# A change to a kernel

A Trainium2 kernel in raw Bass. Each change is traced through the code before it is run; then its result is given, and at the end why.

## The inputs

From the reference program:

~~~python
kernel_name = 'mk_flamingo_gated_d1_seqx_r8_8afc83'
~~~

The reference program's inputs, by name, type and shape:

~~~text
x: float32 [32, 56, 128]
ctx_1024: float32 [32, 1500, 128]
g_xattn: float32 [1]
g_ffn: float32 [1]
L0_xattn_Wq: float32 [128, 128]
L0_xattn_bq: float32 [128]
L0_xattn_Wk: float32 [128, 128]
L0_xattn_bk: float32 [128]
L0_xattn_Wv: float32 [128, 128]
L0_xattn_bv: float32 [128]
L0_xattn_Wo: float32 [128, 128]
L0_xattn_bo: float32 [128]
L0_ffn_router_w: float32 [160, 128]
L0_ffn_expert_bias: float32 [160]
L0_ffn_w_gate: float32 [160, 64, 128]
L0_ffn_w_down: float32 [160, 128, 64]
L0_ffn_w_gate_shared: float32 [64, 128]
L0_ffn_w_down_shared: float32 [128, 64]
~~~

## The kernel

This version passes the check below. Parts that the changes do not touch are left out, as marked.

~~~python
import concourse.bass as bass
from concourse import mybir
from contextlib import ExitStack
def flamingo_gated_block(nc, x, ctx, g_xattn, g_ffn, Wq, bq, Wk, bk, Wv, bv, Wo, bo,
                         router_w, expert_bias, w_gate, w_down, w_gate_shared, w_down_shared, out):
    fp32 = mybir.dt.float32
    fp16 = mybir.dt.float16
    bf16 = mybir.dt.bfloat16
    ALU = mybir.AluOpType
    ACT = mybir.ActivationFunctionType
    AX = mybir.AxisListType
    B, T, D = x.shape
    C = ctx.shape[1]
    H = 16
    d = D // H
    E, I, _ = w_gate.shape
# ... lines 17 to 20 left out
    QSCALE = float(d) ** -0.5
    N = B * T
    PT = 2 * T
    NP = B // 2
    HT = H * T
    KT = 12
    KP = C // KT
    NCH = 3
    CK = C // NCH
    TPC = KT // NCH
    MT = HT // 128
    HG = 4
    GC = HT // HG
    VG = 8
    VC = 3 * T
    OC = 4 * T
    PR = 3
    NTC = 4
    TC = N // NTC
    PPC = NP // NTC
    EG = 4
    GE = E // EG
    EP = E // 2
    GP = GE // 2
    WPP = EP // (B // 2)
# ... lines 46 to 48 left out
    DEN_AT, OUT_AT, NEG_AT = 5, 9, KT - 1
    stk = ExitStack()
    with stk:
        def sb(name, shape, dt=fp32):
            return stk.enter_context(nc.sbuf_tensor(name, shape, dt))
        def sem(name):
            return stk.enter_context(nc.semaphore(name))
        ident = sb("ident", [128, 128])
# ... lines 57 to 63 stand in the diff
        w_raw = sb("w_raw", [128, 4, D])
        wqT = sb("wqT", [D, D])
        woT = sb("woT", [D, D])
        wk_hi = sb("wk_hi", [D, D], fp16)
        wk_lo = sb("wk_lo", [D, D], fp16)
        wv_hi = sb("wv_hi", [D, D], fp16)
        wv_lo = sb("wv_lo", [D, D], fp16)
        wo_m = sb("wo_m", [128, 4, D])
        bqc = sb("bqc", [D, 1])
        bqs = sb("bqs", [D, 1])
        bkc = sb("bkc", [D, 1])
        bvc = sb("bvc", [D, 1])
        bv_rep = sb("bv_rep", [D, PT])
        bo_b = sb("bo_b", [PT, D])
        eb_b = sb("eb_b", [PT, E])
        g_raw = sb("g_raw", [PT, 2])
        tg = sb("tg", [PT, 2])
        xt = sb("xt", [PT, NP, D])
        xc = sb("xc", [PT, NP, D])
        stat = sb("stat", [PT, 5, NP])
        xnT = sb("xnT", [D, N])
        q_hi = sb("q_hi", [D, N], fp16)
        q_lo = sb("q_lo", [D, N], fp16)
        q_stk = sb("q_stk", [128, HG, N], fp16)
        ctx_in = sb("ctx_in", [KP, 2, KT, D])
        ctT = sb("ctT", [D, 2, 2, C], fp16)
        kparts = sb("kparts", [D, 2, 2, C], fp16)
        k_stk = sb("k_stk", [128, 2, HG, C], fp16)
        v_sb = sb("v_sb", [KP, 2, KT, VG, 32])
        q_blk = sb("q_blk", [D, 2, H, T], fp16)
        q_st = sb("q_st", [128, 2, HG, HG, T], fp16)
# ... lines 95 to 101 stand in the diff
        w_in = sb("w_in", [128, WPP, 2, 128])
        w_out = sb("w_out", [128, WPP, 4, 128], fp16)
        w_ring = sb("w_ring", [128, WR, 4, 128], fp16)
        sh_raw = sb("sh_raw", [128, 2, D])
        sg = sb("sg", [128, 2, I], fp16)
        sd = sb("sd", [I, 2, D], fp16)
        r_raw = sb("r_raw", [E // 2, 2, D])
        rT = sb("rT", [D, E])
        top = sb("top", [PT, NP, TOP_K])
        wsum = sb("wsum", [PT, 3, NP])
        w_scratch = nc.dram_tensor("w_scratch", [EP, 128, 4, 128], fp16, kind="Internal").ap()
        def flat(ap, pattern, dt=None):
# ... lines 114 to 121 stand in the diff
        rep = c_words[0:PT, 0:NP * E].rearrange("p (n e) -> p n e", e=E)
        comb = flat(v_sb[0:PT, :, :, :, :], "p a b c e -> p (a b c e)")[:, 0:NP * E].rearrange("p (n e) -> p n e", e=E)
        PW = 3 * GE
        parts = flat(k_stk[0:PT, :, :, :], "p a b c -> p (a b c)", bf16)[:, 0:NP * EG * PW]\
            .rearrange("p (n g w) -> p n g w", g=EG, w=PW)
        combT = q_stk[:, :, :].bitcast(bf16)
        h_words = flat(k_stk[:, :, :, :], "p a b c -> p (a b c)", fp32)
        h_f = h_words[:, 0:NTC * TC].rearrange("p (a t) -> p a t", a=NTC)
        t_words = flat(ctT[:, :, :, :], "p a b c -> p (a b c)")
        h_hi = t_words[:, 0:NTC * TC].rearrange("p (a t) -> p a t", a=NTC)
        h_lo = t_words[:, NTC * TC:2 * NTC * TC].rearrange("p (a t) -> p a t", a=NTC)
        bank = [stk.enter_context(nc.psum_tensor(f"bank{i}", [128, 512], fp32)) for i in range(8)]
        ST = [bank[0], bank[1]]
        SM = [bank[2], bank[3]]
# ... lines 136 to 145 stand in the diff
            nrm_done op_done x2_done w_tr w_hi_done w_lo_done
# ... lines 147 to 153 stand in the diff
         nrm_done, op_done, x2_done, w_tr, w_hi_done, w_lo_done,
         xf_cp, xh_cp, xl_cp, lg_mm, lg_biased, prob_done, top_done, comb_done, part_cast, part_rest, parts_done, cb_tr, cb_cp,
         z_done, c_done, s_done, h_done, hh_done, hl_done, dn_done, y_cp, y_tr, fin_done, stored, dve_chain) = \
            [S[name] for name in names]
        ctx_here = [sem(f"ctx_here{i}") for i in range(2)]
        kst_here = [sem(f"kst_here{i}") for i in range(2)]
        row_here = [sem(f"row_here{i}") for i in range(2)]
# ... lines 161 to 168 stand in the diff
        def num(hu):
            return hu[0] * 2 + hu[1]
        def on(step, n):
            return not isinstance(step[0], int) or 0 <= num(step) - n < B
# ... lines 173 to 180 stand in the diff
                body((h, 1))
            for s in range(loop_to, B + 3):
                body((s // 2, s % 2))
        def tile_at(step, k, late):
            j = k - LAG - late
            return (j, back(step, 2), on(step, 2)) if j >= 0 else (j + KT, back(step, 3), on(step, 3))
# ... lines 187 to 191 left out
        out_pairs = out.rearrange("(n b) t c -> (b t) n c", b=2)
        gate_pairs = w_gate.rearrange("(n e) i h -> n (e i) h", e=2)
        down_pairs = w_down.rearrange("(n e) h i -> n h e i", e=2)
# ... lines 195 to 215 stand in the diff
                g, c = (h // 3, h % 3) if h < 12 else (h - 12, 3)
                p0 = 32 * g + (d * c if c < 3 else 0)
                sp.dma_start(wo_m[p0:p0 + d, c, :], woT[d * h:d * h + d, :]).then_inc(wo_rows, 16)
            sp.wait_ge(q_hi_done, NTC)
            sp.wait_ge(q_lo_done, NTC)
            for g in range(HG):
                for r, part in enumerate((q_hi, q_lo, q_hi)):
                    sp.dma_start(q_stk[32 * r:32 * r + 32, g, :], part[32 * g:32 * g + 32, :]).then_inc(q_rows, 16)
            def body(step):
                if on(step, 1):
                    h, u = back(step, 1)
                    b = num((h, u))
                    read, made = (b - 1) * (2 * KT), b * NCH + NCH
                    if not isinstance(h, int):
                        read, made = sp.to_reg(read), sp.to_reg(made)
                    until(sp, st_done, read)
                    sp.wait_ge(k_lo_done, made)
                    for g in range(HG):
# ... lines 234 to 236 left out
                if on(step, -1) and not (isinstance(step[0], int) and num(step) < 1):
                    h, u = back(step, -1)
                    b = num((h, u))
                    sp.wait_ge(t_done, (b - 1) * NCH)
                    sp.dma_start(ctx_in[:, u, :, :], ctx[bass.ds(b, 1)].rearrange("a (p j) c -> p (a j) c", j=KT))\
                      .then_inc(ctx_here[u], 16)
                if on(step, 1):
                    u = back(step, 1)[1]
                    b = num(back(step, 1))
                    sp.wait_ge(qst_made, b + 1)
                    sp.wait_ge(neg_copied, b + 1)
# ... lines 248 to 250 left out
            for i in range(WPP):
                sp.wait_ge(w_stored[i], 16 * (B // 2))
            for n in range(WR):
                sp.dma_start(w_ring[:, n, :, :], w_scratch[n]).then_inc(ring_here[n], 16)
            with sp.Fori(1, EP // WR) as i:
                for q in range(WR):
                    sp.wait_ge(dn_done, i * (WR * NTC) + (q - WR + 2) * NTC)
                    sp.dma_start(w_ring[:, q, :, :], w_scratch[bass.ds(i * WR + q, 1)].rearrange("a p b c -> p (a b) c"))\
                      .then_inc(ring_here[q], 16)
            for c in range(NTC):
                sp.wait_ge(fin_done, c + 1)
                for b in range(2):
                    sp.dma_start(out.rearrange("(n b) t c -> b t n c", b=2)[b, :, c * PPC:(c + 1) * PPC, :],
                                 xc[b * T:(b + 1) * T, c * PPC:(c + 1) * PPC, :]).then_inc(stored, 16)
            sp.wait_ge(stored, 16 * 2 * NTC)
        @block.gpsimd
        def _(pool):
            made = [0]
            def const(ins):
                made[0] += 1
# ... lines 271 to 301 stand in the diff
                    until(pool, w_tr, h * WPP + (i + 1 - WPP))
                    pool.dma_start(w_in[:, i, 0, :], gate_pairs[bass.ds(h * WPP + i, 1)].rearrange("a p c -> p (a c)"))\
                        .then_inc(w_here[i], 16)
                    pool.dma_start(w_in[:, i, 1, :].rearrange("p (e c) -> p e c", e=2),
                                   down_pairs[bass.ds(h * WPP + i, 1)].rearrange("a h e c -> h (a e) c"))\
                        .then_inc(w_here[i], 16)
            def store_pair(step):
                for _, i in PREP_AT[step[1]]:
                    h = step[0]
                    pool.wait_ge(w_hi_done, h * WPP + (i + 1))
# ... lines 312 to 320 stand in the diff
                    b = num(step)
                    until(pool, sm_done, (b - 1) * (MT * NCH))
                    pool.tensor_tensor(q_blk[:, u, :, :],
                                       q_hi[:, bass.ds(b * T, T)].unsqueeze(1).to_broadcast([D, H, T]),
                                       head_mask[:, :].unsqueeze(2).to_broadcast([D, H, T]), ALU.mult)\
# ... lines 326 to 329 left out
                    load_pair(back(step, -1))
                if on(step, 1):
                    h, u = back(step, 1)
# ... lines 333 to 351 stand in the diff
                act.wait_ge(ln_var, n)
                act.activation(stat[:, 3, :], stat[:, 2, :], ACT.Sqrt).then_inc(ln_root, 1)
            norm_act(1)
# ... lines 355 to 371 stand in the diff
                    for f in range(2):
                        if there:
                            b = num(bt)
# ... lines 375 to 381 stand in the diff
            def values(bt, bank_v, c):
                u = bt[1]
                b = num(bt)
                act.wait_ge(vp_done, b * NCH + (c + 1))
                if c == 0:
                    until(act, pv_done, (b - 1) * KT)
                src = bank_v[0:KP, :].rearrange("p (j n) -> p j n", n=D)
                act.activation(v_sb[:, u, c * TPC:(c + 1) * TPC, 0:4, 0:3 * d],
                               src[:, :, 0:12 * d].rearrange("p j (g n) -> p j g n", g=4), ACT.Copy)
                act.activation(v_sb[:, u, c * TPC:(c + 1) * TPC, 4:8, 0:d],
                               src[:, :, 12 * d:16 * d].rearrange("p j (g n) -> p j g n", g=4), ACT.Copy)\
                   .then_inc(v_copied, 1)
            def evacuate(step, k):
# ... lines 395 to 398 left out
                if k < 0 and on(step, 2):
# ... lines 400 to 404 left out
                    act.activation(neg_row[:, :], EB[0:MT, 0:64].bitcast(fp16), ACT.Copy).then_inc(neg_copied, 1)
                if k >= 0 and on(step, 0):
# ... lines 407 to 409 left out
                    if k % TPC == 0:
                        act.wait_ge(t_done, b * NCH + (c + 1))
                        act.activation(ctT[:, u, 0, c * CK:(c + 1) * CK], pj(step, "T", c)[:, 0:CK],
                                       ACT.Copy).then_inc(ct_hi, 1)
                    if k % TPC == 2:
                        act.wait_ge(kp_done, b * NCH + (c + 1))
                        if c == 0:
                            until(act, sm_done, (b - 1) * (MT * NCH))
                            if not isinstance(h, int) or h > 0:
                                act.wait_ge(kst_here[u], h * (16 * 3 * HG))
                        act.activation(kparts[:, u, 0, c * CK:(c + 1) * CK], pj(step, "K", c)[:, 0:CK],
                                       ACT.Identity, bias=bkc[:, 0:1]).then_inc(k_hi_done, 1)
                    for at, i in PREP_AT[u]:
                        if at == k:
                            act.wait_ge(w_tr, h * WPP + (i + 1))
                            if not isinstance(h, int) or h > 0:
                                act.wait_ge(w_stored[i], h * 16)
# ... lines 427 to 433 stand in the diff
                act.activation(q_hi[:, c * TC:(c + 1) * TC], bank[c][:, 0:TC], ACT.Copy).then_inc(xh_cp, 1)
            act.wait_ge(lg_biased, 6)
            act.activation(prob, prob, ACT.Sigmoid).then_inc(prob_done, 1)
            for r in range(2):
                act.wait_ge(comb_done if r == 0 else part_rest, 1)
                act.activation(parts[:, :, :, r * GE:(r + 1) * GE], comb.rearrange("p n (g e) -> p n g e", g=EG),
                               ACT.Copy).then_inc(part_cast, 1)
            for n in range(NP):
                act.wait_ge(cb_tr, n + 1)
                act.activation(combT[0:PW, :, n * PT:(n + 1) * PT],
                               bank[4 + n % 4][0:PW, 0:EG * PT // 2].bitcast(bf16).rearrange("p (g t) -> p g t", g=EG),
                               ACT.Copy).then_inc(cb_cp, 1)
            for t in range(NTC):
                act.wait_ge(z_done, t + 1)
                act.activation(h_f[0:I, t, :], ZB[t % 2][0:I, 0:TC], ACT.Silu).then_inc(s_done, 1)
                act.wait_ge(s_done, t + 1)
                act.activation(h_hi[0:I, t, :], h_f[0:I, t, :], ACT.Copy).then_inc(hh_done, 1)
            def silu(n, t, first=False):
# ... lines 452 to 455 left out
                act.activation(s_act[:, t % 2, :], ZB[t % 2][:, 0:TC], ACT.Silu).then_inc(s_done, 1)
            def hi_part(n, t):
                act.wait_ge(h_done, n * NTC + (t + 1))
                act.activation(h_hi[:, t, :], h_f[:, t, :], ACT.Copy).then_inc(hh_done, 1)
# ... lines 460 to 472 left out
            for c in range(NTC):
                act.wait_ge(dn_done, EP * NTC + NTC)
                act.activation(xnT[:, c * TC:(c + 1) * TC], YB[c][:, 0:TC], ACT.Copy).then_inc(y_cp, 1)
        @block.vector
        def _(dve):
            v = nc.vector
            chained = [0]
            def link(ins):
                chained[0] += 1
                ins.then_inc(dve_chain, 1)
                dve.wait_ge(dve_chain, chained[0])
            v.memset(wo_m[:, :, :], 0.0).then_inc(o_cleared, 1)
            v.memset(ones_d[:, :], 1.0).then_inc(o_cleared, 1)
            def norm(n):
                link(v.reduce_sum(stat[:, 0, :], xt[:, :, :], axis=AX.X))
                link(v.tensor_scalar(stat[:, 1, :], stat[:, 0, :], -1.0 / D, None, ALU.mult))
                v.tensor_tensor(xc[:, :, :], xt[:, :, :], stat[:, 1, :].unsqueeze(2).to_broadcast([PT, NP, D]),
                                ALU.add).then_inc(ln_sub, 1)
                dve.wait_ge(ln_sq, n)
                link(v.reduce_sum(stat[:, 0, :], sq, axis=AX.X))
                v.tensor_scalar(stat[:, 2, :], stat[:, 0, :], 1.0 / D, EPS_LN, ALU.mult, ALU.add).then_inc(ln_var, 1)
                dve.wait_ge(ln_root, n)
                link(v.reciprocal(stat[:, 4, :], stat[:, 3, :]))
                v.tensor_tensor(xc[:, :, :], xc[:, :, :], stat[:, 4, :].unsqueeze(2).to_broadcast([PT, NP, D]),
                                ALU.mult).then_inc(ln_done, 1)
            for n, (lo, hi) in enumerate(((wk_lo, wk_hi), (wv_lo, wv_hi))):
                dve.wait_ge(wp_cp, n + 2)
                v.tensor_tensor(lo[:, :], bank[n + 1][:, 0:D], hi[:, :], ALU.subtract).then_inc(wp_lo, 1)
# ... lines 501 to 525 stand in the diff
                    until(dve, neg_made, b)
                dve.wait_ge(sm_done, b * (MT * NCH) + (i + 1))
                v.reduce_max(part_max[:, i // NCH, i % NCH:i % NCH + 1], SM[(back(step, 1)[1] + i) % 2][:, 0:CK],
                             axis=AX.X).then_inc(sm_maxed, 1)
            def body(step):
                for k in range(KT):
# ... lines 532 to 534 left out
                    if on(step, 3) and k == LAG:
                        b = num(back(step, 3))
                        dve.wait_ge(pv_done, b * KT + KT)
# ... lines 538 to 541 left out
                    if on(step, 3) and k - 1 == DEN_AT:
# ... lines 543 to 548 left out
                        v.tensor_tensor(o_nrm[:, :, u, :], o_raw[:, :].rearrange("p (n t) -> p n t", t=T),
                                        o_rec[:, :].rearrange("p (n t) -> p n t", t=T), ALU.mult).then_inc(nrm_done, 1)
# ... lines 551 to 556 left out
            def evacuate(step, k):
                c = k // TPC
                if k >= 0 and on(step, 0):
                    h, u = step
                    b = num(step)
                    if k % TPC == 0:
                        dve.wait_ge(ct_hi, b * NCH + (c + 1))
                        v.tensor_tensor(ctT[:, u, 1, c * CK:(c + 1) * CK], pj(step, "T", c)[:, 0:CK],
                                        ctT[:, u, 0, c * CK:(c + 1) * CK], ALU.subtract).then_inc(ct_lo, 1)
                    if k % TPC == 2:
                        dve.wait_ge(k_hi_done, b * NCH + (c + 1))
                        v.scalar_tensor_tensor(out=kparts[:, u, 1, c * CK:(c + 1) * CK],
                                               in0=pj(step, "K", c)[:, 0:CK], scalar=bkc[:, 0:1],
                                               in1=kparts[:, u, 0, c * CK:(c + 1) * CK],
                                               op0=ALU.add, op1=ALU.subtract).then_inc(k_lo_done, 1)
                    for at, i in PREP_AT[u]:
                        if at == k:
                            dve.wait_ge(w_hi_done, h * WPP + (i + 1))
                            v.tensor_tensor(w_out[:, i, 1:4:2, :], EB[:, 0:256].rearrange("p (a b) -> p a b", a=2),
                                            w_out[:, i, 0:4:2, :], ALU.subtract).then_inc(w_lo_done, 1)
# ... lines 577 to 580 left out
                if on(step, 3) and k == OUT_AT and back(step, 3)[1] == 1:
                    h = back(step, 3)[0]
                    dve.wait_ge(op_done, h + 1)
# ... lines 584 to 590 stand in the diff
                dve.wait_ge(xh_cp, c + 1)
                cols = slice(c * TC, (c + 1) * TC)
                v.tensor_copy(xnT[:, cols], bank[c][:, 0:TC]).then_inc(xf_cp, 1)
                v.tensor_tensor(q_lo[:, cols], bank[c][:, 0:TC], q_hi[:, cols], ALU.subtract).then_inc(xl_cp, 1)
            for q in range(6):
                n = min(3, NP - 3 * q)
                dve.wait_ge(lg_mm, q + 1)
                v.tensor_tensor(prob[:, 3 * q:3 * q + n, :],
                                bank[4 + q % 4][0:PT, 0:n * E].rearrange("p (n e) -> p n e", e=E),
                                eb_b[:, :].unsqueeze(1).to_broadcast([PT, n, E]), ALU.add).then_inc(lg_biased, 1)
            dve.wait_ge(prob_done, 1)
            for n in range(NP):
                v.max(top[:, n, :], prob[:, n, :]).then_inc(top_done, 1)
            for n in range(NP):
                dve.wait_ge(top_done, n + 1)
                v.match_replace(rep[:, n, :], top[:, n, :], prob[:, n, :], -1.0).then_inc(top_done, 1)
            link(v.reduce_sum(wsum[:, 0, :], top[:, :, :], axis=AX.X))
            link(v.tensor_scalar(wsum[:, 1, :], wsum[:, 0, :], EPS_TOPK, None, ALU.add))
            link(v.reciprocal(wsum[:, 2, :], wsum[:, 1, :]))
            dve.wait_ge(top_done, 2 * NP)
            link(v.scalar_tensor_tensor(out=comb, in0=rep, scalar=0.0, in1=prob, op0=ALU.is_lt, op1=ALU.mult))
            link(v.tensor_tensor(comb, comb, wsum[:, 2, :].unsqueeze(2).to_broadcast([PT, NP, E]), ALU.mult))
            v.tensor_scalar(comb, comb, ROUTED_SCALE, None, ALU.mult).then_inc(comb_done, 1)
            g4 = comb.rearrange("p n (g e) -> p n g e", g=EG)
            dve.wait_ge(part_cast, 1)
            v.tensor_tensor(g4, g4, parts[:, :, :, 0:GE], ALU.subtract).then_inc(part_rest, 1)
# ... lines 617 to 619 left out
            for t in range(NTC):
                dve.wait_ge(hh_done, t + 1)
                v.tensor_tensor(h_lo[0:I, t, :], h_f[0:I, t, :], h_hi[0:I, t, :], ALU.subtract).then_inc(hl_done, 1)
            def weigh(n, t, first=False):
# ... lines 624 to 627 left out
                v.tensor_tensor(h_f[:, t, :], CB[t % 2][:, 0:TC], s_act[:, t % 2, :], ALU.mult).then_inc(h_done, 1)
            def lo_part(n, t):
                dve.wait_ge(hh_done, n * NTC + (NTC + t + 1))
                v.tensor_tensor(h_lo[:, t, :], h_f[:, t, :], h_hi[:, t, :], ALU.subtract).then_inc(hl_done, 1)
            def pairs(base, first=False):
                for q in range(WR):
                    for t in range(NTC):
                        weigh(base + q, t)
                        if t:
                            lo_part(base + q, t - 1)
                        elif not (first and q == 0):
                            lo_part(base + (q - 1), NTC - 1)
# ... lines 640 to 643 left out
            for c in range(NTC):
                dve.wait_ge(y_tr, c + 1)
                v.scalar_tensor_tensor(out=xc[:, c * PPC:(c + 1) * PPC, :],
                                       in0=bank[4 + c][0:PT, :].rearrange("p (n c) -> p n c", c=D),
                                       scalar=tg[:, 1:2], in1=xt[:, c * PPC:(c + 1) * PPC, :],
# ... lines 649 to 656 stand in the diff
                for i in range(PPC):
                    last = pe.transpose(bank[c][:, i * PT:(i + 1) * PT], xc[:, c * PPC + i, :], ident[0:PT, 0:PT])
                last.then_inc(xn_tr, 1)
            pe.wait_ge(ln_done, 1)
            pe.wait_ge(wp_cp, 4)
            pe.wait_ge(wp_lo, 2)
            for c in range(NTC):
# ... lines 664 to 685 stand in the diff
                pe.wait_ge(exp_done, b * (2 * KT) + (2 * j + 2))
                if j % TPC == 0:
                    pe.wait_ge(v_copied, b * NCH + (j // TPC + 1))
                if j == 0:
                    until(pe, o_copied, b)
                for g in range(VG):
# ... lines 692 to 698 stand in the diff
                h, u = bt
                b = num(bt)
                if j == 0 and f == 0:
                    pe.wait_ge(kst_here[u], h * (16 * 3 * HG) + 16 * 3 * HG)
                    pe.wait_ge(row_here[u], h * 16 + 16)
# ... lines 704 to 711 stand in the diff
                b = num(back(step, 1))
                m, c = i // NCH, i % NCH
# ... lines 714 to 720 left out
            def body(step):
                for k in range(KT):
# ... lines 723 to 734 left out
                    if on(step, 0):
                        h, u = step
                        b = num(step)
                        if k % TPC == 0:
                            if c == 0:
                                pe.wait_ge(ctx_here[u], h * 16 + 16)
                            until(pe, k_hi_done, b * NCH + c)
                            until(pe, k_lo_done, b * NCH + c)
                            for i in range(TPC):
                                last = pe.transpose(pj(step, "T", c)[:, i * KP:(i + 1) * KP],
                                                    ctx_in[:, u, c * TPC + i, :], ident[0:KP, 0:KP])
                            last.then_inc(t_done, 1)
                        if k % TPC == 2:
                            pe.wait_ge(ct_lo, b * NCH + (c + 1))
                            until(pe, v_copied, (b - 1) * NCH + c)
                            for i, (w, part) in enumerate(((wk_hi, 0), (wk_lo, 0), (wk_hi, 1))):
                                last = pe.matmul(pj(step, "K", c)[:, 0:CK], w[:, :],
                                                 ctT[:, u, part, c * CK:(c + 1) * CK], start=(i == 0), stop=(i == 2))
                            last.then_inc(kp_done, 1)
                    if on(step, 1) and k % TPC == 3:
# ... lines 755 to 761 left out
                        for i in range(TPC):
                            cols = slice((c * TPC + i) * KP, (c * TPC + i + 1) * KP)
                            for n, (part, w) in enumerate(((0, wv_hi), (0, wv_lo), (1, wv_hi))):
                                last = pe.matmul(pj(step, "V", c)[0:KP, i * D:(i + 1) * D], ctT[:, u, part, cols],
                                                 w[:, :], start=(n == 0), stop=(n == 2))
                        last.then_inc(vp_done, 1)
                    if on(step, 0):
                        h, u = step
                        for n, (at, i) in enumerate(PREP_AT[u]):
                            if at == k:
# ... lines 772 to 777 left out
                                for a in range(2):
                                    last = pe.transpose(EB[:, a * 128:(a + 1) * 128], w_in[:, i, a, :], ident[:, :])
                                last.then_inc(w_tr, 1)
                    if on(step, 3) and k == DEN_AT:
# ... lines 782 to 785 left out
                        else:
                            pe.wait_ge(neg_copied, min(num(back(step, 1)), B))
# ... lines 788 to 792 left out
                    if on(step, 3) and k == OUT_AT and back(step, 3)[1] == 1:
# ... lines 794 to 797 left out
                        for n in range(4):
                            last = pe.matmul(EB[0:PT, 0:D], o_nrm[:, n, :, :].rearrange("p a t -> p (a t)"),
                                             wo_m[:, n, :], start=(n == 0), stop=(n == 3))
                        last.then_inc(op_done, 1)
                    if on(step, 1) and k == NEG_AT:
# ... lines 803 to 805 left out
                        if on(step, 3):
                            pe.wait_ge(rec_done, num(back(step, 3)) * 2 + 2)
                            if back(step, 3)[1] == 1:
# ... lines 809 to 815 stand in the diff
            pe.wait_ge(x2_done, NP)
            for q in range(6):
                n = min(3, NP - 3 * q)
# ... lines 819 to 821 left out
                for i in range(n):
                    last = pe.matmul(bank[4 + q % 4][0:PT, i * E:(i + 1) * E],
                                     xnT[:, (3 * q + i) * PT:(3 * q + i + 1) * PT], rT[:, :], start=True, stop=True)
                last.then_inc(lg_mm, 1)
            pe.wait_ge(parts_done, 1)
            for n in range(NP):
                if n >= 4:
                    pe.wait_ge(cb_cp, n - 3)
                out_b = bank[4 + n % 4][0:PW, 0:EG * PT // 2].bitcast(bf16)
                for g in range(EG):
                    last = pe.transpose(out_b[:, g * PT:(g + 1) * PT], parts[:, n, g, :], identb[0:PT, 0:PT])
                last.then_inc(cb_tr, 1)
            pe.wait_ge(cb_cp, NP)
# ... lines 835 to 838 left out
            for t in range(NTC):
                if t >= 2:
                    pe.wait_ge(s_done, t - 1)
                for i, (a, b) in enumerate(hilo):
                    last = pe.matmul(ZB[t % 2][0:I, 0:TC], sg[:, a, :], xparts[b][:, t * TC:(t + 1) * TC],
                                     start=(i == 0), stop=(i == 2))
                last.then_inc(z_done, 1)
            def down(n, t, q, shared=False, end=False):
                pe.wait_ge(hl_done, n * NTC + (NTC + t + 1))
                for i, (a, b) in enumerate(hilo):
                    rows = slice(0, I if shared else 128)
                    w = sd[:, a, :] if shared else w_ring[:, q, 2 + a, :]
                    last = pe.matmul(YB[t][:, 0:TC], w, hparts[b][rows, t, :], start=(shared and i == 0),
                                     stop=(end and i == 2), skip_group_check=True)
                last.then_inc(dn_done, 1)
            def pairs(i, g, first=False):
                for q in range(WR):
                    n = i * WR + q
                    for t in range(NTC):
# ... lines 858 to 862 left out
                        for j, (a, b) in enumerate(hilo):
                            last = pe.matmul(ZB[t % 2][:, 0:TC], w_ring[:, q, a, :], xparts[b][:, t * TC:(t + 1) * TC],
                                             start=(j == 0), stop=(j == 2))
                        last.then_inc(z_done, 1)
# ... lines 867 to 869 left out
                        pe.matmul(CB[t % 2][:, 0:TC], expand[0:PW, :, :].rearrange("p e i -> p (e i)")[:, bass.ds(at, 128)],
                                  combT[0:PW, g, t * TC:(t + 1) * TC], start=True, stop=True).then_inc(c_done, 1)
# ... lines 872 to 877 left out
            for c in range(NTC):
                pe.wait_ge(y_cp, c + 1)
                for i in range(PPC):
                    last = pe.transpose(bank[4 + c][0:PT, i * D:(i + 1) * D],
                                        xnT[:, (c * PPC + i) * PT:(c * PPC + i + 1) * PT], ident[:, :])
                last.then_inc(y_tr, 1)
# ... lines 884 to 905 left out
~~~

## The check

Each version is built for the chip and then run in the instruction-level simulator with its race detector on. The run must end, and the outputs must be finite and agree with the reference within bounds. A version can fail by a data race, a semaphore race, a deadlock, NaN or inf, wrong values, a read of memory that it has not written, or a refusal by the build. The simulator fills memory that was never written with NaN and refuses most reads of bytes that still belong to an earlier tile.

## Change 1, to the kernel above

~~~diff
--- before.py
+++ after.py
@@ -57,7 +57,7 @@
         ident16 = sb("ident16", [128, 128], fp16)
         identb = sb("identb", [128, 128], bf16)
         head_mask = sb("head_mask", [128, H], fp16)
-        stack_mask = sb("stack_mask", [128, HG], fp16)
+        stack_mask = sb("stack_mask", [96, HG], fp16)
         den_pick = sb("den_pick", [128, 128])
         expand = sb("expand", [128, GE, I], bf16)
         ones_d = sb("ones_d", [D, PT])
@@ -95,7 +95,7 @@
         part_max = sb("part_max", [128, MT, NCH])
         neg_max = sb("neg_max", [128, MT], fp16)
         neg_row = sb("neg_row", [MT, 128], fp16)
-        p_exp = sb("p_exp", [KP, PR, HT])
+        p_exp = sb("p_exp", [128, PR, HT])
         o_raw = sb("o_raw", [128, OC])
         o_rec = sb("o_rec", [128, OC])
         o_nrm = sb("o_nrm", [128, 4, 2, T])
@@ -114,8 +114,8 @@
             a = ap.rearrange(pattern)
             return a.bitcast(dt) if dt is not None else a
         k_words = flat(kparts[:, :, :, :], "p a b c -> p (a b c)", fp32)
-        sq = k_words[0:PT, 0:NP * D].rearrange("p (n c) -> p n c", c=D)
-        q_tmp = k_words[:, 0:TC]
+        sq = flat(p_exp[0:PT, :, :], "p a b -> p (a b)")[:, 0:NP * D].rearrange("p (n c) -> p n c", c=D)
+        q_tmp = flat(p_exp[:, :, :], "p a b -> p (a b)")[:, 0:TC]
         s_act = k_words[:, 0:2 * TC].rearrange("p (a t) -> p a t", a=2)
         prob = flat(p_exp[0:PT, :, :], "p a b -> p (a b)")[:, 0:NP * E].rearrange("p (n e) -> p n e", e=E)
         c_words = flat(ctx_in[:, :, :, :], "p a b c -> p (a b c)")
@@ -136,10 +136,11 @@
         OB = bank[4]
         PJ = [bank[5], bank[6]]
         EB = bank[7]
+        SH = bank[4]
         YB = [bank[0], bank[1], bank[2], bank[3]]
         ZB = [bank[4], bank[5]]
         CB = [bank[6], bank[7]]
-        names = """consts small_in x_in wp_tr wp_cp wp_lo ln_sub ln_sq ln_var ln_root ln_done xn_tr xn_cp gates
+        names = """consts weights_in small_in late_in x_in wp_tr wp_cp wp_lo ln_sub ln_sq ln_var ln_root ln_done xn_tr xn_cp bqs_made gates_made bv_made
             q_mm q_hi_done q_lo_done q_rows wo_rows cv_mm pre_done sh_tr sh_cp sh_lo o_cleared
             t_done ct_hi ct_lo kp_done k_hi_done k_lo_done vp_done v_copied qblk_made qst_made
             sm_done sm_maxed neg_made neg_tr neg_copied st_done exp_done pv_done o_copied den_done rec_done
@@ -147,7 +148,7 @@
             xf_cp xh_cp xl_cp lg_mm lg_biased prob_done top_done comb_done part_cast part_rest parts_done cb_tr cb_cp
             z_done c_done s_done h_done hh_done hl_done dn_done y_cp y_tr fin_done stored dve_chain""".split()
         S = {name: sem(name) for name in names}
-        (consts, small_in, x_in, wp_tr, wp_cp, wp_lo, ln_sub, ln_sq, ln_var, ln_root, ln_done, xn_tr, xn_cp, gates,
+        (consts, weights_in, small_in, late_in, x_in, wp_tr, wp_cp, wp_lo, ln_sub, ln_sq, ln_var, ln_root, ln_done, xn_tr, xn_cp, bqs_made, gates_made, bv_made,
          q_mm, q_hi_done, q_lo_done, q_rows, wo_rows, cv_mm, pre_done, sh_tr, sh_cp, sh_lo, o_cleared,
          t_done, ct_hi, ct_lo, kp_done, k_hi_done, k_lo_done, vp_done, v_copied, qblk_made, qst_made,
          sm_done, sm_maxed, neg_made, neg_tr, neg_copied, st_done, exp_done, pv_done, o_copied, den_done, rec_done,
@@ -161,8 +162,8 @@
         w_here = [sem(f"w_here{i}") for i in range(WPP)]
         w_stored = [sem(f"w_stored{i}") for i in range(WPP)]
         ring_here = [sem(f"ring_here{i}") for i in range(WR)]
-        NCONST = 21
-        NSMALL = 14
+        IDENT, MASKS, V_ONES, K_ONES, NCONST = 2, 12, 13, 14, 18
+        NSMALL = 7
         def back(hu, n):
             v = hu[1] - n
             return (hu[0] + v // 2, v % 2)
@@ -173,8 +174,10 @@
         def until(eng, s, value):
             if not isinstance(value, int) or value > 0:
                 eng.wait_ge(s, value)
-        def attention(eng, body, loop_to=B):
+        def attention(eng, body, loop_to=B, before={}):
             for s in range(4):
+                if s in before:
+                    before[s]()
                 body((s // 2, s % 2))
             with eng.Fori(2, loop_to // 2) as h:
                 body((h, 0))
@@ -195,21 +198,21 @@
         block = stk.enter_context(nc.Block())
         @block.sync
         def _(sp):
-            sp.dma_start(xt[0:T, :, :], x.rearrange("(n b) t c -> b t n c", b=2)[0]).then_inc(x_in, 16)
-            sp.dma_start(xt[T:PT, :, :], x.rearrange("(n b) t c -> b t n c", b=2)[1]).then_inc(x_in, 16)
+            for b in range(2):
+                sp.dma_start(xt[b * T:(b + 1) * T, :, :], x.rearrange("(n b) t c -> b t n c", b=2)[b]).then_inc(x_in, 16)
             for n, w in enumerate((Wq, Wk, Wv, Wo)):
-                sp.dma_start(w_raw[:, n, :], w).then_inc(small_in, 16)
+                sp.dma_start(w_raw[:, n, :], w).then_inc(weights_in, 16)
             for dst, src in ((bqc, bq), (bkc, bk), (bvc, bv)):
                 sp.dma_start(dst[:, :], src.rearrange("(p a) -> p a", a=1)).then_inc(small_in, 16)
+            sp.dma_start(ctx_in[:, 0, :, :], ctx[0].rearrange("(p j) c -> p j c", j=KT)).then_inc(ctx_here[0], 16)
             sp.dma_start(bo_b[:, :], row(bo).to_broadcast([PT, D])).then_inc(small_in, 16)
             sp.dma_start(eb_b[:, :], row(expert_bias).to_broadcast([PT, E])).then_inc(small_in, 16)
             for n, g in enumerate((g_xattn, g_ffn)):
                 sp.dma_start(g_raw[:, n:n + 1], row(g).to_broadcast([PT, 1])).then_inc(small_in, 16)
-            sp.dma_start(sh_raw[0:I, 0, :], w_gate_shared).then_inc(small_in, 16)
-            sp.dma_start(sh_raw[:, 1, 0:I], w_down_shared).then_inc(small_in, 16)
-            sp.dma_start(r_raw[:, :, :], router_w.rearrange("(a p) h -> p a h", a=2)).then_inc(small_in, 16)
-            sp.dma_start(ctx_in[:, 0, :, :], ctx[0].rearrange("(p j) c -> p j c", j=KT)).then_inc(ctx_here[0], 16)
             sp.dma_start(ctx_in[:, 1, :, :], ctx[1].rearrange("(p j) c -> p j c", j=KT)).then_inc(ctx_here[1], 16)
+            sp.dma_start(sh_raw[0:I, 0, :], w_gate_shared).then_inc(late_in, 16)
+            sp.dma_start(sh_raw[:, 1, 0:I], w_down_shared).then_inc(late_in, 16)
+            sp.dma_start(r_raw[:, :, :], router_w.rearrange("(a p) h -> p a h", a=2)).then_inc(late_in, 16)
             sp.wait_ge(wp_cp, 4)
             sp.wait_ge(o_cleared, 1)
             for h in range(H):
@@ -271,31 +274,23 @@
                 ins.then_inc(consts, 1)
                 pool.wait_ge(consts, made[0])
             const(pool.memset(ident[:, :], 0.0))
-            const(pool.memset(head_mask[:, :], 1.0))
-            const(pool.memset(den_pick[:, :], 0.0))
-            const(pool.memset(expand[:, :, :], 0.0))
             const(pool.affine_select(out=ident[:, :], in_=ident[:, :], compare_op=ALU.not_equal, fill=1.0,
                                      base=0, pattern=[[-1, 128]], channel_multiplier=1))
+            assert made[0] == IDENT
+            const(pool.memset(head_mask[:, :], 1.0))
             const(pool.affine_select(out=head_mask[:, :], in_=head_mask[:, :], compare_op=ALU.is_ge, fill=0.0,
                                      base=0, pattern=[[-d, H]], channel_multiplier=1))
+            const(pool.affine_select(out=head_mask[:, :], in_=head_mask[:, :], compare_op=ALU.is_ge, fill=0.0,
+                                     base=d - 1, pattern=[[d, H]], channel_multiplier=-1))
+            const(pool.tensor_copy(ident16[:, :], ident[:, :]))
+            const(pool.tensor_copy(identb[:, :], ident[:, :]))
+            for r in range(3):
+                const(pool.tensor_copy(stack_mask[32 * r:32 * r + 32, :], head_mask[32 * r:32 * r + 32, 4 * r:4 * r + 4]))
+            const(pool.memset(den_pick[:, :], 0.0))
             dp = den_pick[:, :].rearrange("p (a b) -> p a b", b=32)
             const(pool.affine_select(out=dp, in_=dp, compare_op=ALU.not_equal, fill=1.0,
                                      base=3 * d, pattern=[[32, 4], [0, 32]], channel_multiplier=-1))
-            const(pool.affine_select(out=head_mask[:, :], in_=head_mask[:, :], compare_op=ALU.is_ge, fill=0.0,
-                                     base=d - 1, pattern=[[d, H]], channel_multiplier=-1))
-            for r in range(3):
-                const(pool.affine_select(out=expand[:, :, :], in_=expand[:, :, :], compare_op=ALU.not_equal,
-                                         fill=1.0, base=GE * r, pattern=[[1, GE], [0, I]], channel_multiplier=-1))
-            const(pool.tensor_copy(ident16[:, :], ident[:, :]))
-            const(pool.tensor_copy(identb[:, :], ident[:, :]))
-            const(pool.memset(stack_mask[96:128, :], 0.0))
-            for r in range(3):
-                const(pool.tensor_copy(stack_mask[32 * r:32 * r + 32, :], head_mask[32 * r:32 * r + 32, 4 * r:4 * r + 4]))
-            const(pool.memset(q_stk[96:128, :, :], 0.0))
-            const(pool.memset(k_stk[96:128, :, :, :], 0.0))
-            const(pool.memset(v_sb[:, :, :, :, :], 1.0))
-            const(pool.memset(k_stk[96:97, :, :, :], 1.0))
-            assert made[0] == NCONST
+            assert made[0] == MASKS
             def load_pair(step):
                 for _, i in PREP_AT[step[1]]:
                     h = step[0]
@@ -312,9 +307,20 @@
                     pool.wait_ge(w_lo_done, h * WPP + (i + 1))
                     pool.dma_start(w_scratch[bass.ds(h * WPP + i, 1)].rearrange("a p b c -> p (a b) c"), w_out[:, i, :, :])\
                         .then_inc(w_stored[i], 16)
+            def ones():
+                const(pool.memset(v_sb[:, :, :, :, :], 1.0))
+                assert made[0] == V_ONES
+                const(pool.memset(k_stk[96:97, :, :, :], 1.0))
+                assert made[0] == K_ONES
+                pool.wait_ge(q_rows, 16 * 3 * HG)
+            def spread():
+                const(pool.memset(expand[:, :, :], 0.0))
+                for r in range(3):
+                    const(pool.affine_select(out=expand[:, :, :], in_=expand[:, :, :], compare_op=ALU.not_equal,
+                                             fill=1.0, base=GE * r, pattern=[[1, GE], [0, I]], channel_multiplier=-1))
+                assert made[0] == NCONST
             load_pair((0, 0))
-            pool.wait_ge(q_rows, 16 * 3 * HG)
-            pool.wait_ge(consts, NCONST)
+            pool.wait_ge(q_hi_done, NTC)
             def body(step):
                 if on(step, 0):
                     h, u = step
@@ -333,19 +339,18 @@
                     b = num((h, u))
                     until(pool, st_done, (b - 1) * (2 * KT))
                     for g in range(HG):
-                        last = pool.tensor_tensor(q_st[:, u, g, :, :],
-                                                  q_stk[:, g, bass.ds(b * T, T)].unsqueeze(1).to_broadcast([128, HG, T]),
-                                                  stack_mask[:, :].unsqueeze(2).to_broadcast([128, HG, T]), ALU.mult)
+                        last = pool.tensor_tensor(q_st[0:96, u, g, :, :],
+                                                  q_stk[0:96, g, bass.ds(b * T, T)].unsqueeze(1).to_broadcast([96, HG, T]),
+                                                  stack_mask[:, :].unsqueeze(2).to_broadcast([96, HG, T]), ALU.mult)
                     last.then_inc(qst_made, 1)
-            attention(pool, body, B - 2)
+            attention(pool, body, B - 2, {1: ones, 2: spread})
         @block.scalar
         def _(act):
             for n, w in enumerate((wqT, wk_hi, wv_hi, woT)):
                 act.wait_ge(wp_tr, n + 1)
                 act.activation(w[:, :], bank[n][:, 0:D], ACT.Copy).then_inc(wp_cp, 1)
             act.wait_ge(small_in, 16 * NSMALL)
-            act.activation(tg[:, :], g_raw[:, :], ACT.Tanh).then_inc(gates, 1)
-            act.activation(bqs[:, :], bqc[:, :], ACT.Copy, scale=QSCALE).then_inc(gates, 1)
+            act.activation(bqs[:, :], bqc[:, :], ACT.Copy, scale=QSCALE).then_inc(bqs_made, 1)
             def norm_act(n):
                 act.wait_ge(ln_sub, n)
                 act.activation(sq, xc[:, :, :], ACT.Square).then_inc(ln_sq, 1)
@@ -355,17 +360,19 @@
             for c in range(NTC):
                 act.wait_ge(xn_tr, c + 1)
                 act.activation(xnT[:, c * TC:(c + 1) * TC], bank[c][:, 0:TC], ACT.Copy).then_inc(xn_cp, 1)
-            act.wait_ge(gates, 2)
+            act.wait_ge(bqs_made, 1)
             for c in range(NTC):
                 act.wait_ge(q_mm, c + 1)
-                act.activation(q_hi[:, c * TC:(c + 1) * TC], bank[4 + c][:, 0:TC], ACT.Identity,
+                act.activation(q_hi[:, c * TC:(c + 1) * TC], bank[c][:, 0:TC], ACT.Identity,
                                bias=bqs[:, 0:1], scale=QSCALE).then_inc(q_hi_done, 1)
-            act.wait_ge(sh_tr, 1)
-            act.activation(sg[:, 0, :], bank[0][:, 0:I], ACT.Copy).then_inc(sh_cp, 1)
-            act.wait_ge(sh_tr, 2)
-            act.activation(sd[:, 0, :], bank[1][0:I, 0:D], ACT.Copy).then_inc(sh_cp, 1)
-            act.wait_ge(sh_tr, 3)
-            act.activation(rT[:, :], bank[2][:, 0:E], ACT.Copy).then_inc(sh_cp, 1)
+            def gates_and_shared():
+                act.activation(tg[:, :], g_raw[:, :], ACT.Tanh).then_inc(gates_made, 1)
+                act.wait_ge(cv_mm, 1)
+                act.wait_ge(sh_tr, 3)
+                act.activation(sg[:, 0, :], SH[:, 0:I], ACT.Copy).then_inc(sh_cp, 1)
+                act.activation(sd[:, 0, :], SH[0:I, I:I + D], ACT.Copy).then_inc(sh_cp, 1)
+                act.activation(rT[:, :], SH[:, I + D:I + D + E], ACT.Copy).then_inc(sh_cp, 1)
+                act.wait_ge(consts, V_ONES)
             def body(step):
                 for k in range(KT):
                     j, bt, there = tile_at(step, k, 0)
@@ -375,7 +382,7 @@
                             act.wait_ge(st_done, b * (2 * KT) + (2 * j + f + 1))
                             if f == 0:
                                 until(act, pv_done, b * KT + (j - PR + 1))
-                            act.activation(p_exp[:, j % PR, f * 448:(f + 1) * 448], ST[f][0:KP, 0:448],
+                            act.activation(p_exp[0:KP, j % PR, f * 448:(f + 1) * 448], ST[f][0:KP, 0:448],
                                            ACT.Exp).then_inc(exp_done, 1)
                         if f == 0:
                             evacuate(step, k - 1)
@@ -427,7 +434,7 @@
                             act.activation(w_out[:, i, 0:4:2, :],
                                            EB[:, 0:256].rearrange("p (a b) -> p a b", a=2),
                                            ACT.Copy).then_inc(w_hi_done, 1)
-            attention(act, body)
+            attention(act, body, B, {1: gates_and_shared})
             norm_act(2)
             for c in range(NTC):
                 act.wait_ge(xn_tr, NTC + c + 1)
@@ -501,25 +508,26 @@
             dve.wait_ge(x_in, 32)
             norm(1)
             dve.wait_ge(small_in, 16 * NSMALL)
-            dve.wait_ge(o_cleared, 2)
-            v.tensor_scalar(bv_rep[:, :], ones_d[:, :], bvc[:, 0:1], None, ALU.mult).then_inc(gates, 1)
-            dve.wait_ge(gates, 2)
+            dve.wait_ge(bqs_made, 1)
             for c in range(NTC):
                 dve.wait_ge(q_hi_done, c + 1)
                 if c:
                     dve.wait_ge(q_lo_done, c)
-                link(v.tensor_scalar(q_tmp, bank[4 + c][:, 0:TC], QSCALE, bqs[:, 0:1], ALU.mult, ALU.add))
+                link(v.tensor_scalar(q_tmp, bank[c][:, 0:TC], QSCALE, bqs[:, 0:1], ALU.mult, ALU.add))
                 v.tensor_tensor(q_lo[:, c * TC:(c + 1) * TC], q_tmp, q_hi[:, c * TC:(c + 1) * TC],
                                 ALU.subtract).then_inc(q_lo_done, 1)
-            dve.wait_ge(cv_mm, 1)
-            link(v.tensor_tensor(bo_b[:, :], bank[3][0:PT, 0:D], bo_b[:, :], ALU.add))
-            link(v.tensor_scalar(bo_b[:, :], bo_b[:, :], tg[:, 0:1], None, ALU.mult))
-            v.tensor_tensor(xt[:, :, :], xt[:, :, :], bo_b[:, :].unsqueeze(1).to_broadcast([PT, NP, D]),
-                            ALU.add).then_inc(pre_done, 1)
-            dve.wait_ge(sh_cp, 2)
-            v.tensor_tensor(sg[:, 1, :], bank[0][:, 0:I], sg[:, 0, :], ALU.subtract).then_inc(sh_lo, 1)
-            v.tensor_tensor(sd[:, 1, :], bank[1][0:I, 0:D], sd[:, 0, :], ALU.subtract).then_inc(sh_lo, 1)
-            dve.wait_ge(consts, NCONST)
+            dve.wait_ge(o_cleared, 2)
+            v.tensor_scalar(bv_rep[:, :], ones_d[:, :], bvc[:, 0:1], None, ALU.mult).then_inc(bv_made, 1)
+            def constant_term():
+                dve.wait_ge(cv_mm, 1)
+                link(v.tensor_tensor(bo_b[:, :], SH[0:PT, I + D + E:I + 2 * D + E], bo_b[:, :], ALU.add))
+                dve.wait_ge(gates_made, 1)
+                link(v.tensor_scalar(bo_b[:, :], bo_b[:, :], tg[:, 0:1], None, ALU.mult))
+                v.tensor_tensor(xt[:, :, :], xt[:, :, :], bo_b[:, :].unsqueeze(1).to_broadcast([PT, NP, D]),
+                                ALU.add).then_inc(pre_done, 1)
+                dve.wait_ge(sh_cp, 2)
+                v.tensor_tensor(sg[:, 1, :], SH[:, 0:I], sg[:, 0, :], ALU.subtract).then_inc(sh_lo, 1)
+                v.tensor_tensor(sd[:, 1, :], SH[0:I, I:I + D], sd[:, 0, :], ALU.subtract).then_inc(sh_lo, 1)
             def maxima(step, i):
                 b = num(back(step, 1))
                 if i == 0:
@@ -584,7 +592,7 @@
                     v.scalar_tensor_tensor(out=xt[:, bass.ds(h, 1), :], in0=EB[0:PT, 0:D].unsqueeze(1),
                                            scalar=tg[:, 0:1], in1=xt[:, bass.ds(h, 1), :],
                                            op0=ALU.mult, op1=ALU.add).then_inc(x2_done, 1)
-            attention(dve, body)
+            attention(dve, body, B, {1: constant_term})
             dve.wait_ge(x2_done, NP)
             norm(2)
             for c in range(NTC):
@@ -649,8 +657,8 @@
                                        op0=ALU.mult, op1=ALU.add).then_inc(fin_done, 1)
         @block.tensor
         def _(pe):
-            pe.wait_ge(consts, NCONST)
-            pe.wait_ge(small_in, 16 * NSMALL)
+            pe.wait_ge(consts, IDENT)
+            pe.wait_ge(weights_in, 16 * 4)
             for n in range(4):
                 pe.transpose(bank[n][:, 0:D], w_raw[:, n, :], ident[:, :]).then_inc(wp_tr, 1)
             def transpose_tokens(c):
@@ -664,22 +672,28 @@
                 transpose_tokens(c)
             for c in range(NTC):
                 pe.wait_ge(xn_cp, c + 1)
-                pe.matmul(bank[4 + c][:, 0:TC], wqT[:, :], xnT[:, c * TC:(c + 1) * TC], start=True, stop=True)\
+                pe.matmul(bank[c][:, 0:TC], wqT[:, :], xnT[:, c * TC:(c + 1) * TC], start=True, stop=True)\
                   .then_inc(q_mm, 1)
-            pe.transpose(bank[0][:, 0:I], sh_raw[0:I, 0, :], ident[0:I, 0:I]).then_inc(sh_tr, 1)
-            pe.transpose(bank[1][0:I, 0:D], sh_raw[:, 1, 0:I], ident[:, :]).then_inc(sh_tr, 1)
-            for a in range(2):
-                last = pe.transpose(bank[2][:, a * (E // 2):(a + 1) * (E // 2)], r_raw[:, a, :],
-                                    ident[0:E // 2, 0:E // 2])
-            last.then_inc(sh_tr, 1)
-            pe.wait_ge(gates, 3)
-            pe.matmul(bank[3][0:PT, 0:D], bv_rep[:, :], woT[:, :], start=True, stop=True).then_inc(cv_mm, 1)
-            pe.wait_ge(q_hi_done, NTC)
-            pe.wait_ge(q_lo_done, NTC)
-            pe.wait_ge(sh_cp, 3)
-            pe.wait_ge(sh_lo, 2)
-            pe.wait_ge(pre_done, 1)
-            pe.wait_ge(wo_rows, 16 * H)
+            def shared_and_router():
+                pe.wait_ge(late_in, 16 * 3)
+                pe.transpose(SH[:, 0:I], sh_raw[0:I, 0, :], ident[0:I, 0:I]).then_inc(sh_tr, 1)
+                pe.transpose(SH[0:I, I:I + D], sh_raw[:, 1, 0:I], ident[:, :]).then_inc(sh_tr, 1)
+                for a in range(2):
+                    last = pe.transpose(SH[:, I + D + a * (E // 2):I + D + (a + 1) * (E // 2)], r_raw[:, a, :],
+                                        ident[0:E // 2, 0:E // 2])
+                last.then_inc(sh_tr, 1)
+                pe.wait_ge(bv_made, 1)
+                pe.matmul(SH[0:PT, I + D + E:I + 2 * D + E], bv_rep[:, :], woT[:, :], start=True, stop=True)\
+                  .then_inc(cv_mm, 1)
+                pe.wait_ge(q_hi_done, NTC)
+                pe.wait_ge(q_lo_done, NTC)
+                pe.wait_ge(consts, MASKS)
+            def before_values():
+                pe.wait_ge(consts, K_ONES)
+                pe.wait_ge(sh_cp, 3)
+                pe.wait_ge(sh_lo, 2)
+                pe.wait_ge(pre_done, 1)
+                pe.wait_ge(wo_rows, 16 * H)
             def value_product(bt, j):
                 h, u = bt
                 b = num(bt)
@@ -692,7 +706,7 @@
                     at, w = (0, VC) if g < 4 else (VC, T)
                     src = VC * g if g < 4 else 4 * VC + T * (g - 4)
                     last = pe.matmul(OB[32 * (g % 4):32 * (g % 4) + 32, at:at + w],
-                                     v_sb[:, u, j, g, :], p_exp[:, j % PR, src:src + w],
+                                     v_sb[:, u, j, g, :], p_exp[0:KP, j % PR, src:src + w],
                                      start=(j == 0 and g < 4), stop=(j == KT - 1), skip_group_check=True)
                 last.then_inc(pv_done, 1)
             def scores(bt, j, f):
@@ -704,8 +718,8 @@
                 until(pe, exp_done, b * (2 * KT) + (2 * j + f - 1))
                 for g in (2 * f, 2 * f + 1):
                     last = pe.matmul(ST[f][0:KP, (g % 2) * GC:(g % 2 + 1) * GC],
-                                     k_stk[:, u, g, j * KP:(j + 1) * KP],
-                                     q_st[:, u, g, :, :].rearrange("p a t -> p (a t)"), start=True, stop=True)
+                                     k_stk[0:97, u, g, j * KP:(j + 1) * KP],
+                                     q_st[0:97, u, g, :, :].rearrange("p a t -> p (a t)"), start=True, stop=True)
                 last.then_inc(st_done, 1)
             def maxima(step, i):
                 u = back(step, 1)[1]
@@ -809,7 +823,8 @@
                                 pe.wait_ge(x2_done, back(step, 3)[0] + 1)
                         pe.wait_ge(neg_made, b + 1)
                         pe.transpose(EB[0:MT, 0:64].bitcast(fp16), neg_max[:, :], ident16[:, :]).then_inc(neg_tr, 1)
-            attention(pe, body)
+            attention(pe, body, B, {1: shared_and_router, 2: before_values})
+            pe.wait_ge(consts, NCONST)
             pe.wait_ge(ln_done, 2)
             for c in range(NTC):
                 transpose_tokens(c)
~~~

### Trace

1. Hunks in order.
- `stack_mask` becomes 96 rows; `p_exp` becomes 128 rows.
- `sq` and `q_tmp` move from `kparts` to `p_exp`.
- `SH = bank[4]` is added, the same bank as `OB`. `gates` splits into `bqs_made`, `gates_made`, `bv_made`; `weights_in` and `late_in` are new.
- The constants get milestones 2, 12, 13, 14, 18; NSMALL becomes 7.
- `attention` takes `before` hooks.
- SP loads are reordered over three semaphores.
- Pool constants are reordered. The memsets of rows 96:128 of `q_stk`, `k_stk` and `stack_mask` are dropped; `ones` and `spread` are deferred.
- Pool builds only `q_st[0:96]`.
- ACT and DVE: q uses `bank[c]`; the gate, shared and constant-term work is deferred to before step 1.
- PE: early waits shrink, `shared_and_router` runs before step 1, `before_values` before step 2, and scores use 97 rows.

2. Shapes. `(g % 2) * GC` against 448 gives GC=224, HT=896, T=56, PT=112. D=128 and d=8. Six groups of three pairs fit NP=16, so B=32, N=1792, TC=448. The stated packing fits E=128, GE=32, I=64.

3. Constant counts. The ident memset and select make 2. Head mask adds 3 (5), `ident16` and `identb` 2 (7), three stack copies (10), `den_pick` two (12=MASKS). `v_sb` makes 13, `k_stk[96:97]` 14, expand 1+3 makes 18. All the asserts hold. Each `const` waits for its own increment, so Pool-to-Pool reads across cores are ordered, as the Trainium skill's GPSIMD page asks.

4. DMA counts. `small_in` gets three biases, `bo_b`, `eb_b` and two gates: 7. `weights_in` gets 4, `late_in` 3. Every wait is for the full 16 per DMA, so all the data has landed. PE reads `w_raw` after `weights_in` 64 and `sh_raw`/`r_raw` after `late_in` 48.

5. Are rows 96 and up read unwritten? Scores read `k_stk[0:97]`: rows 0..95 come under `kst_here`, and row 96 comes from `ones`, covered by `pe.wait_ge(consts, K_ONES)` before step 2, the first step with scores (`on(step, 2)`). `q_st` rows 0..95 come from Pool and the rest from SP under `row_here`. The destination lines are left out; the only nonzero constant row was 96, so the row it pairs with is 96. The Pool product reads `q_stk[0:96]` and a 96-row mask. `combT` is used in 0:PW, with PW=96, after it is written. Nothing printed reads rows 97..127 of the old zeroes.

6. Ones in `v_sb`. ACT first writes values in step 1, after `act.wait_ge(consts, V_ONES)`. The memset cannot overwrite values. PE reads them from step 2 on. The memset of `k_stk` row 96 touches none of the SP rows.

7. `p_exp` aliases. `sq` needs 2048 words and `q_tmp` 448, out of 3·896=2688. DVE reads `sq` behind `ln_sq` and then writes `q_tmp`, reusing it only after `q_lo_done` c. The first Exp is in step 2, behind `st_done`; PE had waited for `q_lo_done` 4 before step 1. In norm 2, ACT writes `sq` after `ln_sub` 2, which follows `x2_done` NP, hence the last value product. `prob` is written by DVE after its own reads of `sq`. `kparts` is now free for step 0, which ACT may start before DVE ends q.

8. q in banks 0..3. The matmul into `bank[c]` waits for `xn_cp` c+1, after ACT's read. DVE reads `bank[c]` after `q_hi_done` c+1, so ACT is by then on another bank. SM (banks 2, 3) is first written in step 1 and ST in step 2, both after q_hi and q_lo are 4. Step 0 uses banks 5, 6, 7, which q no longer touches.

9. Does a hook deadlock? PE body 0 needs `ctx_here`, ACT/DVE body 0 evacuations and `load_pair((0, 0))`, issued before Pool waits for `q_hi_done`. None of those needs a hook. Before step 1, PE needs `late_in`, `bv_made` (DVE made it before body 0), q counts and MASKS. ACT makes `gates_made` first, then waits for `cv_mm` and `sh_tr`, both PE's. DVE waits for `cv_mm`, `gates_made`, `sh_cp` 2. ACT then waits for V_ONES; Pool reaches it after body 0. Pool waits for `q_rows` after making 14, and SP gives those rows from `wp_cp`, `o_cleared` and q. PE before step 2 waits for things all made before the others' step 1. No cycle appears; Pool's lines 326 to 329 are left out.

10. SH layout. Columns 0:64, 64:192, 192:320, 320:448 fit one 512-word bank. The closing matmul has `start=True`, which clears bits and not data, per the Trainium skill's PSUM page, so the transposed words survive. `OB` is first written in step 2, after `sh_cp` 3, `sh_lo` 2 and `pre_done` 1.

11. Can two engines be in bank 4 at once? ACT waits for `cv_mm` and `sh_tr` 3, so no PE write remains; DVE also waits for `cv_mm`. But then ACT's three copies and DVE's `SH[0:PT, I + D + E:...]` read are unordered, and at `sh_cp` 2 DVE may read while ACT copies `rT`. The Trainium skill's PSUM page counts read against read on one bank and quadrant as a collision on the chip. Before the change those reads sat in banks 0 to 3 apart. All the accesses here are reads, so no value depends on their order; whether the simulator's detector flags two reads is not settled by the code. This stays open as the main risk.

12. Remaining reads. `tg` is read behind `gates_made`, `bqs` behind `bqs_made`, `bv_rep` behind `bv_made`. `ones_d` follows `o_cleared` 2. `bo_b` and `g_raw` follow `small_in`. `ident16` and `den_pick` follow MASKS. `expand` and `identb` follow NCONST after attention. DVE's dropped NCONST wait guards nothing it reads; its later write of `comb` over `v_sb` follows PE's reads. Four more semaphores and no wider free dimension raise no space question.

13. Weighing. No write is left unordered and no read lacks a writer. The only doubt is the ACT/DVE read pair on bank 4, which a detector built on conflicting writes would let through. The riskiest new write access, the reuse of bank 4 by value products, is closed by `pe.wait_ge(sh_cp, 3)`, `sh_lo` 2 and `pre_done`. The forecast is a pass, with a bank conflict as the second possibility.

Verdict before the run: it passes the check (chance of passing: 72 in 100).

### Result

The version failed with a data race.

~~~text
PsumBankConflict: PSUM bank conflict (core 0): Activation READ(bank4) and the earlier DVE READ(bank4) both use PSUM bank 4, partitions 0-31, and nothing orders them: the earlier instruction is DVE instruction #30 and engine Activation is only synchronized with DVE instructions through #28.
Prior Instruction I-1964 : DVE TensorTensor wait:S[cv_mm]>=1 out=[dt.float32@bo_b_set:[[128, 112], [1, 128]]] in=[dt.float32@bank4_set+352:[[512, 112], [1, 128]], dt.float32@bo_b_set:[[128, 112], [1, 128]]] op=AluOpType.add  update:S[dve_chain]++1
Current Instruction I-794 : ACT Activation wait:S[sh_tr]>=3 out=[dt.float16@sg_set:[[128, 128], [1, 64]]] in=[dt.float32@bank4_set:[[512, 128], [1, 64]], 0, 1, 0] func=ActivationFunctionType.Copy  update:S[sh_cp]++1
~~~

## Trying a fix

Step 11 found this: DVE #30, the `bo_b` add reading bank 4 at +352, is unordered with ACT's `sg` copy, since ACT is synchronized only through #28. Both have `cv_mm` alone in common. Waiting for `sh_cp` 3 before any DVE read also separates the `rT` copy from the later subtractions.

~~~diff
--- before.py
+++ after.py
@@ -521,4 +521,5 @@
             def constant_term():
                 dve.wait_ge(cv_mm, 1)
+                dve.wait_ge(sh_cp, 3)
                 link(v.tensor_tensor(bo_b[:, :], SH[0:PT, I + D + E:I + 2 * D + E], bo_b[:, :], ALU.add))
                 dve.wait_ge(gates_made, 1)
@@ -526,5 +527,4 @@
                 v.tensor_tensor(xt[:, :, :], xt[:, :, :], bo_b[:, :].unsqueeze(1).to_broadcast([PT, NP, D]),
                                 ALU.add).then_inc(pre_done, 1)
-                dve.wait_ge(sh_cp, 2)
                 v.tensor_tensor(sg[:, 1, :], SH[:, 0:I], sg[:, 0, :], ALU.subtract).then_inc(sh_lo, 1)
                 v.tensor_tensor(sd[:, 1, :], SH[0:I, I:I + D], sd[:, 0, :], ALU.subtract).then_inc(sh_lo, 1)
~~~

All three ACT copies of bank 4 now complete before DVE's first read of it. The new wait closes no cycle: ACT's copies need only PE's `cv_mm` and `sh_tr`, and `gates_made` comes before them. PE reuses the bank after `sh_lo` 2 and `pre_done`. No count or space changes. The remaining risk is a second fault, such as one at left-out lines, that the first hid. Chance of passing: 85 in 100.

The patched version passed the check.

The run confirms that ordering ACT's copies before DVE's reads closes the reported pair; it does not test the move of the wait apart from its rise to 3, and the patched version was not run on a chip. The patch cures the fault and keeps the change, giving up the overlap of the constant term with the copies. `bank[0]`, unused between the last read of q there and step 2, could hold that product instead, but the subtractions would still need `sh_cp` 3.

## Why change 1 failed

The deciding rule goes by bank and partitions, reads against reads and disjoint columns included; the message and the Trainium skill's PSUM page both give it. Before the change DVE read the constant term in `bank[3]` while ACT used `bank[0]`, `bank[1]` and `bank[2]`, so separate banks protected these reads.

A chip would be harmed if the reads overlap: the PSUM page measured ScalarE-read with VectorE-read raising `PSUM_COLLISION`, mostly with wrong data.

The trace in hindsight. Step 11 found the exact pair and also the `sh_cp` 2 pair, and cited the page that counts read against read. It then left the matter open because "All the accesses here are reads, so no value depends on their order". That inference is false on a chip, where colliding reads mostly return wrong data. Step 13 assumed that "a detector built on conflicting writes would let through" the pair. Nothing printed supports that detector. The waits on `cv_mm` and `sh_tr` showed the missing order before the run. The patched version has neither pair.

Step 2's E=128 is wrong. The message prints `bank4_set+352`; with I=64 and D=128, `I + D + E` gives E=160, GE=40 and PW=120. Step 10's columns are then 0:64, 64:192, 192:352 and 352:480, still within 512. Step 5's PW=96 becomes 120; `combT` is still written over 0:PW before it is read, so that conclusion stands.

To carry over. When a change packs results from separate PSUM banks into one, check that any two accesses to that bank by different engines on the same 32-partition quadrant are ordered, reads against reads and disjoint columns included. That ACT and DVE both wait on PE gives no order between the two.
